# A change to a kernel

A Trainium2 kernel in Tile. Each change is traced through the code before it is run; then its result is given, and at the end why.

## The inputs

From the reference program:

~~~python
kernel_name = 'mk_adj_resnorm_d2_adj_256_fabafa'
def setup_inputs(seed: int = 0):
    np.random.seed(seed)
    _w = jnp.asarray
    def _rec_inputs():
        import jax
        import jax.numpy as jnp
        _gk = jax.random.key(seed)
        x = -0.0002928 + 1 * jax.random.normal(jax.random.fold_in(_gk, 1), (16, 1024, 256), jnp.float32)
        _a = jax.random.bernoulli(jax.random.fold_in(_gk, 2), 0.03125, (1024, 1024))
        _a = jnp.logical_or(_a, jnp.swapaxes(_a, -1, -2))
        _a = jnp.logical_or(_a, jnp.eye(1024, dtype=bool))
        _af = _a.astype(jnp.float32)
        _af = _af * jax.random.uniform(jax.random.fold_in(_gk, 3), (1024, 1024), jnp.float32, 0.05, 5.06092)
        adj = _af
        return x, adj
    x, adj = _rec_inputs()
    def _L0_gnn_setup():
        import jax, jax.numpy as jnp
        import numpy as np
        HEADS = 4
        key = jax.random.key(seed)
        k1, k2, k3 = jax.random.split(key, 3)
        B, N, C = (16, 1024, 256)
        x = jax.random.normal(k1, (B, N, C), dtype=jnp.float32)
        para = jnp.ones((1, C, 32, 32), dtype=jnp.float32)
        adj = jax.random.normal(k2, (N, N), dtype=jnp.float32)
        kv_w = jax.random.normal(k3, (C, 2 * C), dtype=jnp.float32) * 0.02
        return {'x': x, 'para': para, 'adj': adj, 'kv_w': kv_w}
    _L0_gnn_all = _L0_gnn_setup()
    _L0_gnn_in = {k: v for k, v in _L0_gnn_all.items() if k in ('para', 'kv_w', )}
    del _L0_gnn_all
    def _L1_gnn_setup():
        import jax, jax.numpy as jnp
        import numpy as np
        EPS = 1e-05
        def _batchnorm(x, gamma, beta):
            mu = jnp.mean(x, axis=0)
            var = jnp.var(x, axis=0)
            return (x - mu) * jax.lax.rsqrt(var + EPS) * gamma + beta
        key = jax.random.key(seed)
        ks = jax.random.split(key, 4)
        b, n, d, h, o = (32, 2048, 256, 512, 256)
        features = jax.random.normal(ks[0], (b, n, d), dtype=jnp.float32)
        A = jax.random.uniform(ks[1], (n, n), dtype=jnp.float32)
        lim1 = float(np.sqrt(6.0 / (d + h)))
        W1 = jax.random.uniform(ks[2], (h, d), minval=-lim1, maxval=lim1, dtype=jnp.float32)
        b1 = jnp.zeros((h,), jnp.float32)
        lim2 = float(np.sqrt(6.0 / (h + o)))
        W2 = jax.random.uniform(ks[3], (o, h), minval=-lim2, maxval=lim2, dtype=jnp.float32)
        b2 = jnp.zeros((o,), jnp.float32)
        g1 = jnp.ones((h,), jnp.float32)
        be1 = jnp.zeros((h,), jnp.float32)
        g2 = jnp.ones((o,), jnp.float32)
        be2 = jnp.zeros((o,), jnp.float32)
        return {'features': features, 'A': A, 'W1': W1, 'b1': b1, 'g1': g1, 'be1': be1, 'W2': W2, 'b2': b2, 'g2': g2, 'be2': be2}
    _L1_gnn_all = _L1_gnn_setup()
    _L1_gnn_in = {k: v for k, v in _L1_gnn_all.items() if k in ('W1', 'b1', 'g1', 'be1', 'W2', 'b2', 'g2', 'be2', )}
    del _L1_gnn_all
    return {
        "x": x,
        "adj": adj,
        "L0_gnn_para": _L0_gnn_in["para"],
        "L0_gnn_kv_w": _L0_gnn_in["kv_w"],
        "L1_gnn_W1": _L1_gnn_in["W1"],
        "L1_gnn_b1": _L1_gnn_in["b1"],
        "L1_gnn_g1": _L1_gnn_in["g1"],
        "L1_gnn_be1": _L1_gnn_in["be1"],
        "L1_gnn_W2": _L1_gnn_in["W2"],
        "L1_gnn_b2": _L1_gnn_in["b2"],
        "L1_gnn_g2": _L1_gnn_in["g2"],
        "L1_gnn_be2": _L1_gnn_in["be2"],
    }
~~~

## The kernel

This version passes the check below. Parts that the changes do not touch are left out, as marked.

~~~python
from contextlib import ExitStack
import numpy as np
import concourse.bass as bass
import concourse.tile as tile
from concourse import mybir
from concourse.masks import make_identity
from concourse._compat import with_exitstack
F32 = mybir.dt.float32
I32 = mybir.dt.int32
AF = mybir.ActivationFunctionType
ALU = mybir.AluOpType
AX = mybir.AxisListType
PSUM = bass.MemoryType.PSUM
DRAM = bass.MemoryType.DRAM
P = 128
HALF = 512
EPS = 1e-5
DEN_LIMIT = 1e25
@with_exitstack
def general_path(
    ctx: ExitStack,
    tc: tile.TileContext,
# ... lines 23 to 35 left out
):
    nc = tc.nc
    B, N, C = x.shape
    H = 4
    D = C // H
    NCH = N // P
    CC = C // P
    FH = W1.shape[0]
    HC = FH // P
    scale = float((1.0 + 1e-06) / (np.sqrt(D) + 1e-06))
    const = ctx.enter_context(tc.tile_pool(name="g_const", bufs=1))
    small = ctx.enter_context(tc.tile_pool(name="g_small", bufs=4))
    dram = ctx.enter_context(tc.tile_pool(name="g_scratch", bufs=1, space=DRAM))
    ps_s = ctx.enter_context(tc.tile_pool(name="g_ps_s", bufs=2, space=PSUM))
    ps_t = ctx.enter_context(tc.tile_pool(name="g_ps_t", bufs=2, space=PSUM))
    ps_o = ctx.enter_context(tc.tile_pool(name="g_ps_o", bufs=2, space=PSUM))
    def tile_s(name):
        return ps_s.tile([P, N], F32, tag="s", name=name)
    def tile_t(name):
        return ps_t.tile([P, HALF], F32, tag="t", name=name)
    def tile_o(name):
        return ps_o.tile([P, D], F32, tag="o", name=name)
    x1_d = [dram.tile([P, NCH, C], F32, tag=f"x1_{b}", name=f"x1_{b}") for b in range(B)]
    h_d = [dram.tile([P, HC, N], F32, tag=f"h_{b}", name=f"h_{b}") for b in range(B)]
    ident = const.tile([P, P], F32, name="ident")
    make_identity(nc, ident)
    mean_w = const.tile([P, P], F32, name="mean_w")
    nc.gpsimd.memset(mean_w, 1.0 / C)
    ones = const.tile([P, 1], F32, name="ones")
    nc.gpsimd.memset(ones, 1.0)
    mhalf = const.tile([P, NCH], F32, name="mhalf")
    nc.gpsimd.memset(mhalf, -0.5)
    def rsqrt(dst, src, eps):
        n = dst.shape[1]
        if eps:
            nc.gpsimd.tensor_scalar(dst, src, eps, None, ALU.add)
            src = dst
        nc.gpsimd.tensor_tensor(dst, src, mhalf[:, :n], ALU.pow)
    def layernorm(t, name):
        st = small.tile([P, NCH, 6], F32, tag="ln_st", name=f"st_{name}")
        mv = small.tile([P, NCH, 2], F32, tag="ln_mv", name=f"mv_{name}")
        rstd = small.tile([P, NCH], F32, tag="ln_rs", name=f"rs_{name}")
        for n in range(NCH):
            nc.vector.bn_stats(st[:, n, :], t[:, n, :])
            nc.vector.bn_aggr(mv[:, n, :], st[:, n, :])
        rsqrt(rstd, mv[:, :, 1], EPS)
        for n in range(NCH):
            nc.vector.tensor_scalar(
                t[:, n, :], t[:, n, :], mv[:, n, 0:1], rstd[:, n : n + 1], ALU.subtract, ALU.mult
            )
    cols = {}
    def load_columns():
        for name, src, k in (
            ("b1", b1, HC), ("g1", g1, HC), ("be1", be1, HC),
            ("b2", b2, CC), ("g2", g2, CC), ("be2", be2, CC),
        ):
            cols[name] = const.tile([P, k], F32, name=f"col_{name}")
            nc.gpsimd.dma_start(cols[name], src.rearrange("(k p) -> p k", p=P))
    w1T = const.tile([P, CC, FH], F32, name="w1T")
    w2T = const.tile([P, HC, C], F32, name="w2T")
    graph = ExitStack()
    adj_pool = graph.enter_context(tc.tile_pool(name="g_adj", bufs=1))
    adj_s = adj_pool.tile([P, NCH, N], F32, name="adj_s")
    with (
        tc.tile_pool(name="g_l0c", bufs=1) as l0c,
        tc.tile_pool(name="g_xp", bufs=3) as xp,
        tc.tile_pool(name="g_xTp", bufs=2) as xTp,
        tc.tile_pool(name="g_crp", bufs=1) as crp,
        tc.tile_pool(name="g_wgp", bufs=NCH) as wgp,
        tc.tile_pool(name="g_qkv", bufs=2) as qkv,
        tc.tile_pool(name="g_pp", bufs=3) as pp,
        tc.tile_pool(name="g_ptp", bufs=3) as ptp,
    ):
        para_s = l0c.tile([P, CC, N], F32, name="para_s")
        kvw_s = l0c.tile([P, CC, 2 * C], F32, name="kvw_s")
        st = {}
        def load_x(b):
            t = xp.tile([P, NCH, C], F32, tag="x", name=f"x_{b}")
            nc.sync.dma_start(t, x[b].rearrange("(n p) c -> p n c", p=P))
            st[b] = {"x": t}
# ... lines 116 to 120 left out
        def prologue(b):
# ... lines 122 to 124 left out
            def step(f, *a):
                steps.append((f, a))
            def begin():
                s["xT"] = xTp.tile([P, CC, N], F32, tag="xT", name=f"xT_{b}")
                csum = small.tile([P, NCH], F32, tag="csum", name=f"csum_{b}")
                nc.vector.tensor_reduce(csum, xt, AX.X, ALU.add)
                s["ncol"] = small.tile([P, NCH], F32, tag="ncol", name=f"ncol_{b}")
                nc.vector.tensor_scalar(s["ncol"], csum, -1.0 / C, None, ALU.mult)
            def transpose_x(c, half):
                pt = tile_t(f"pxT_{b}_{c}_{half}")
                for j in range(4):
                    nc.tensor.transpose(
                        pt[:, j * P : (j + 1) * P], xt[:, 4 * half + j, c * P : (c + 1) * P], ident
                    )
                nc.vector.tensor_copy(s["xT"][:, c, half * HALF : (half + 1) * HALF], pt)
            def row_means():
                ps = tile_s(f"pcr_{b}")
                for half in range(2):
                    hs = slice(half * HALF, (half + 1) * HALF)
                    for c in range(CC):
                        nc.tensor.matmul(
                            ps[:, hs], mean_w, s["xT"][:, c, hs], start=(c == 0), stop=(c == CC - 1)
                        )
                s["crow"] = crp.tile([P, N], F32, tag="crow", name=f"crow_{b}")
                nc.scalar.copy(s["crow"], ps)
            def weights(n):
                w = wgp.tile([P, N], F32, tag="wg", name=f"wg_{b}_{n}")
                nc.scalar.activation(w, s["crow"], AF.Abs, bias=s["ncol"][:, n : n + 1])
                nc.scalar.activation(w, w, AF.Tanh, scale=0.5)
                nc.vector.scalar_tensor_tensor(
                    w, w, 1.0, adj_s[:, n, :], op0=ALU.subtract, op1=ALU.mult
                )
                s["wg", n] = w
            def graph_mm(c, part):
                if part == 0:
                    s["pg"] = tile_s(f"pg_{b}_{c}")
                    if c == 0:
                        s["qT"] = qkv.tile([P, CC, N], F32, tag="qT", name=f"qT_{b}")
# ... lines 163 to 176 left out
            def keys(kc):
                if kc == 0:
                    s["kT"] = qkv.tile([P, CC, N], F32, tag="kT", name=f"kT_{b}")
                ps = tile_s(f"pk_{b}_{kc}")
                for c in range(CC):
                    for half in range(2):
                        hs = slice(half * HALF, (half + 1) * HALF)
                        nc.tensor.matmul(
                            ps[:, hs], kvw_s[:, c, kc * P : (kc + 1) * P], s["xT"][:, c, hs],
                            start=(c == 0), stop=(c == CC - 1),
                        )
                nc.scalar.copy(s["kT"][:, kc, :], ps)
            def values(pair):
                if pair == 0:
                    s["v"] = qkv.tile([P, NCH, C], F32, tag="v", name=f"v_{b}")
# ... lines 192 to 218 left out
        A = {}
        def scores(i):
# ... lines 221 to 230 left out
            nmax = small.tile([P, 1], F32, tag="nmax", name=f"nmax_{i}")
            nc.vector.tensor_reduce(nmax, ps, AX.X, ALU.max, negate=True)
            p = pp.tile([P, N], F32, tag="p", name=f"p_{i}")
            den = small.tile([P, 1], F32, tag="den", name=f"den_{i}")
            nc.scalar.activation(p, ps, AF.Exp, bias=nmax, scale=1.0, accum_out=den)
            rden = small.tile([P, 1], F32, tag="rden", name=f"rden_{i}")
            nc.vector.reciprocal(rden, den)
            A[i] = {"p": p, "rden": rden}
        def transpose_p(i):
            p = A[i]["p"]
            pT = ptp.tile([P, NCH, P], F32, tag="pT", name=f"pT_{i}")
            for half in range(2):
# ... lines 243 to 249 left out
                if half == 0:
                    nc.vector.tensor_copy(dst, pt)
                else:
                    nc.scalar.copy(dst, pt)
            A[i]["pT"] = pT
# ... lines 255 to 293 left out
    def transpose_weights(src, dst, rows, colsn, pool):
        t = pool.tile([P, rows // P, colsn], F32, name=f"wl_{rows}")
        nc.sync.dma_start(t, src.rearrange("(r p) c -> p r c", p=P))
        for c in range(colsn // P):
            pt = tile_t(f"pw_{rows}_{c}")
            for r in range(rows // P):
                nc.tensor.transpose(pt[:, r * P : (r + 1) * P], t[:, r, c * P : (c + 1) * P], ident)
            nc.vector.tensor_copy(dst[:, c, :], pt[:, :rows])
    bn1_st = const.tile([P, HC, 2 * B, 6], F32, name="bn1_st")
    bn2_st = const.tile([P, CC, 2 * B, 6], F32, name="bn2_st")
    with (
        tc.tile_pool(name="g_wl", bufs=1) as wl,
        tc.tile_pool(name="g_ah", bufs=1) as ah,
        tc.tile_pool(name="g_x1p", bufs=3) as x1p,
        tc.tile_pool(name="g_aggp", bufs=2) as aggp,
        tc.tile_pool(name="g_hp", bufs=2) as hp,
    ):
        transpose_weights(W1, w1T, FH, C, wl)
        transpose_weights(W2, w2T, C, FH, wl)
        rows = ah.tile([P, NCH], F32, name="rows")
        diag = ah.tile([P, NCH], F32, name="diag")
        deg = ah.tile([P, NCH], F32, name="deg")
        dinv = ah.tile([P, NCH], F32, name="dinv")
        scr = ah.tile([P, P], F32, name="scr")
        ahT = ah.tile([P, NCH, N], F32, name="ahT")
# ... lines 319 to 348 left out
        def aggregate(b):
            xt = x1p.tile([P, NCH, C], F32, tag="x1", name=f"x1l_{b}")
            nc.sync.dma_start(xt, x1_d[b])
            t = aggp.tile([P, CC, N], F32, tag="agg", name=f"agg_{b}")
# ... lines 353 to 363 left out
        def linear1(b):
            t = agg.pop(b)
            ht = hp.tile([P, HC, N], F32, tag="h", name=f"hw_{b}")
# ... lines 367 to 387 left out
    def batchnorm_coeffs(stats, gamma, k, name):
        mv = const.tile([P, k, 2], F32, name=f"{name}_mv")
        sg = const.tile([P, k], F32, name=f"{name}_sg")
        for j in range(k):
            nc.vector.bn_aggr(mv[:, j, :], stats[:, j].rearrange("p a s -> p (a s)"))
        rsqrt(sg, mv[:, :, 1], EPS)
        nc.vector.tensor_mul(sg, sg, gamma)
        return mv, sg
    with tc.tile_pool(name="g_o2p", bufs=1) as o2p:
        o2T = [
            o2p.tile([P, CC, N], F32, tag=f"o2_{b}", name=f"o2_{b}") for b in range(B)
        ]
        with tc.tile_pool(name="g_hl", bufs=3) as hl:
            mv1, sg1 = batchnorm_coeffs(bn1_st, cols["g1"], HC, "bn1")
            for b in range(B):
                ht = hl.tile([P, HC, N], F32, tag="hl", name=f"hl_{b}")
# ... lines 404 to 429 left out
        with tc.tile_pool(name="g_fin", bufs=4) as fin:
            mv2, sg2 = batchnorm_coeffs(bn2_st, cols["g2"], CC, "bn2")
            for b in range(B):
                xt = fin.tile([P, NCH, C], F32, tag="xf", name=f"xf_{b}")
# ... lines 434 to 471 left out
):
    nc = tc.nc
    B, N, C = x.shape
    H = 4
    D = C // H
    NCH = N // P
    CC = C // P
    FH = W1.shape[0]
    HC = FH // P
    scale = float((1.0 + 1e-06) / (np.sqrt(D) + 1e-06))
    const = ctx.enter_context(tc.tile_pool(name="const", bufs=1))
    small = ctx.enter_context(tc.tile_pool(name="small", bufs=4))
    dram = ctx.enter_context(tc.tile_pool(name="scratch", bufs=1, space=DRAM))
    ps_s = ctx.enter_context(tc.tile_pool(name="ps_s", bufs=2, space=PSUM))
    ps_t = ctx.enter_context(tc.tile_pool(name="ps_t", bufs=2, space=PSUM))
    ps_o = ctx.enter_context(tc.tile_pool(name="ps_o", bufs=2, space=PSUM))
    def tile_s(name):
        return ps_s.tile([P, N], F32, tag="s", name=name)
    def tile_t(name):
        return ps_t.tile([P, HALF], F32, tag="t", name=name)
    def tile_o(name):
        return ps_o.tile([P, HALF], F32, tag="o", name=name)
    x1_d = [dram.tile([P, NCH, C], F32, tag=f"x1_{b}", name=f"x1_{b}") for b in range(B)]
    c_d = [dram.tile([1, N], F32, tag=f"c_{b}", name=f"c_{b}") for b in range(B)]
    den_d = [dram.tile([2, HALF], F32, tag=f"den_{g}", name=f"den_{g}") for g in range(B * H)]
    h_d = [dram.tile([P, HC, N], F32, tag=f"h_{b}", name=f"h_{b}") for b in range(B)]
    ident = const.tile([P, P], F32, name="ident")
    make_identity(nc, ident)
    ones = const.tile([P, D], F32, name="ones")
    nc.gpsimd.memset(ones, 1.0)
    mhalf = const.tile([P, NCH], F32, name="mhalf")
    nc.gpsimd.memset(mhalf, -0.5)
    def rsqrt(dst, src, eps):
        n = dst.shape[1]
        if eps:
            nc.gpsimd.tensor_scalar(dst, src, eps, None, ALU.add)
            src = dst
        nc.gpsimd.tensor_tensor(dst, src, mhalf[:, :n], ALU.pow)
    def layernorm(t, name):
        st = small.tile([P, NCH, 6], F32, tag="ln_st", name=f"st_{name}")
        mv = small.tile([P, NCH, 2], F32, tag="ln_mv", name=f"mv_{name}")
        rstd = small.tile([P, NCH], F32, tag="ln_rs", name=f"rs_{name}")
        for n in range(NCH):
            nc.vector.bn_stats(st[:, n, :], t[:, n, :])
            nc.vector.bn_aggr(mv[:, n, :], st[:, n, :])
        rsqrt(rstd, mv[:, :, 1], EPS)
        for n in range(NCH):
            nc.vector.tensor_scalar(
                t[:, n, :], t[:, n, :], mv[:, n, 0:1], rstd[:, n : n + 1], ALU.subtract, ALU.mult
            )
    cols = {}
    def load_columns():
        for name, src, k in (
            ("b1", b1, HC), ("g1", g1, HC), ("be1", be1, HC),
            ("b2", b2, CC), ("g2", g2, CC), ("be2", be2, CC),
        ):
            cols[name] = const.tile([P, k], F32, name=f"col_{name}")
            nc.gpsimd.dma_start(cols[name], src.rearrange("(k p) -> p k", p=P))
    graph = ExitStack()
    adj_pool = graph.enter_context(tc.tile_pool(name="adj", bufs=1))
    adj_s = adj_pool.tile([P, NCH, N], F32, name="adj_s")
    with (
        tc.tile_pool(name="l0c", bufs=1) as l0c,
        tc.tile_pool(name="xp", bufs=3) as xp,
        tc.tile_pool(name="xTp", bufs=1) as xTp,
        tc.tile_pool(name="crp", bufs=1) as crp,
        tc.tile_pool(name="wgp", bufs=NCH) as wgp,
        tc.tile_pool(name="qkv", bufs=2) as qkv,
        tc.tile_pool(name="pp", bufs=4) as pp,
        tc.tile_pool(name="accp", bufs=2) as accp,
        tc.tile_pool(name="rdp", bufs=1) as rdp,
        tc.tile_pool(name="op", bufs=2) as op,
    ):
        para_s = l0c.tile([P, CC, N], F32, name="para_s")
        kvw_s = l0c.tile([P, CC, 2 * C], F32, name="kvw_s")
        r_all = l0c.tile([P, B * H, 4, 2], F32, name="r_all")
        st = {}
        def load_x(b):
            t = xp.tile([P, NCH, C], F32, tag="x", name=f"x_{b}")
            nc.sync.dma_start(t, x[b].rearrange("(n p) c -> p n c", p=P))
            st[b] = {"x": t}
        load_x(0)
        nc.sync.dma_start(adj_s, adj.rearrange("(n p) m -> p n m", p=P))
        nc.sync.dma_start(kvw_s, kv_w.rearrange("(c p) k -> p c k", p=P))
        nc.sync.dma_start(para_s, para.rearrange("o (c p) i j -> p (o c) (i j)", p=P))
        load_columns()
        def prologue(b):
            s = st[b]
            xt = s["x"]
            first, steps, side = [], [], []
            def step(f, *a):
                steps.append((f, a))
            def begin():
                s["xT"] = xTp.tile([P, CC, N], F32, tag="xT", name=f"xT_{b}")
                csum = small.tile([P, NCH], F32, tag="csum", name=f"csum_{b}")
                nc.vector.tensor_reduce(csum, xt, AX.X, ALU.add)
                s["ccol"] = small.tile([P, NCH], F32, tag="ccol", name=f"ccol_{b}")
                nc.vector.tensor_scalar(s["ccol"], csum, 1.0 / C, None, ALU.mult)
                ncol = small.tile([P, NCH], F32, tag="ncol", name=f"ncol_{b}")
                nc.vector.tensor_scalar(ncol, csum, -1.0 / C, None, ALU.mult)
                nc.sync.dma_start(c_d[b].rearrange("o (n p) -> p (o n)", p=P), ncol)
                s["crow"] = crp.tile([P, N], F32, tag="crow", name=f"crow_{b}")
                nc.sync.dma_start(s["crow"], c_d[b][0].partition_broadcast(P))
            def transpose_x(c, half):
                if c == 0 and half == 0:
                    begin()
                pt = tile_t(f"pxT_{b}_{c}_{half}")
                for j in range(4):
                    nc.tensor.transpose(
                        pt[:, j * P : (j + 1) * P], xt[:, 4 * half + j, c * P : (c + 1) * P], ident
                    )
                nc.vector.tensor_copy(s["xT"][:, c, half * HALF : (half + 1) * HALF], pt)
            def weights_abs(n):
                w = wgp.tile([P, N], F32, tag="wg", name=f"wg_{b}_{n}")
                nc.scalar.activation(w, s["crow"], AF.Abs, bias=s["ccol"][:, n : n + 1])
                s["wg", n] = w
            def weights_tanh(n):
                w = s["wg", n]
                nc.scalar.activation(w, w, AF.Tanh, scale=0.5)
                nc.vector.scalar_tensor_tensor(
                    w, w, 1.0, adj_s[:, n, :], op0=ALU.subtract, op1=ALU.mult
                )
            def graph_mm(c, half, part):
                if part == 0:
                    s["pg"] = tile_t(f"pg_{b}_{c}_{half}")
                    if c == 0 and half == 0:
                        s["qT"] = qkv.tile([P, CC, N], F32, tag="qT", name=f"qT_{b}")
                ps = s["pg"]
                hs = slice(half * HALF, (half + 1) * HALF)
                for n in (2 * part, 2 * part + 1):
                    nc.tensor.matmul(
                        ps, xt[:, n, c * P : (c + 1) * P], s["wg", n][:, hs],
                        start=(n == 0), stop=(n == NCH - 1),
                    )
                if part == 3:
                    q = s["qT"][:, c, hs]
                    nc.vector.scalar_tensor_tensor(
                        q, ps, -scale, para_s[:, c, hs], op0=ALU.mult, op1=ALU.mult
                    )
                    nc.scalar.activation(q, q, AF.Relu)
            def keys(kc, half):
                if kc == 0 and half == 0:
                    s["kT"] = qkv.tile([P, CC, N], F32, tag="kT", name=f"kT_{b}")
                ps = tile_t(f"pk_{b}_{kc}_{half}")
                hs = slice(half * HALF, (half + 1) * HALF)
                for c in range(CC):
                    nc.tensor.matmul(
                        ps, kvw_s[:, c, kc * P : (kc + 1) * P], s["xT"][:, c, hs],
                        start=(c == 0), stop=(c == CC - 1),
                    )
                nc.scalar.copy(s["kT"][:, kc, hs], ps)
            def values(pair):
                if pair == 0:
                    s["v"] = qkv.tile([P, NCH, C], F32, tag="v", name=f"v_{b}")
                pt = tile_t(f"pv_{b}_{pair}")
                for j in range(2):
                    n = 2 * pair + j
                    for c in range(CC):
                        nc.tensor.matmul(
                            pt[:, j * C : (j + 1) * C], s["xT"][:, c, n * P : (n + 1) * P],
                            kvw_s[:, c, C : 2 * C], start=(c == 0), stop=(c == CC - 1),
                        )
                nc.vector.tensor_copy(
                    s["v"][:, 2 * pair : 2 * pair + 2, :].rearrange("p n c -> p (n c)"), pt
                )
            for c in range(CC):
                for half in range(2):
                    first.append((transpose_x, (c, half)))
            for i in range(4):
                step(values, i)
                step(keys, i // 2, i % 2)
            for c in range(CC):
                for half in range(2):
                    for part in range(4):
                        step(graph_mm, c, half, part)
            for n in range(NCH):
                side.append((weights_abs, (n,)))
                side.append((weights_tanh, (n,)))
            return first, steps, side
        PAIRS = H // 2
        units = [
            (b, pr, qh, m) for b in range(B) for pr in range(PAIRS) for qh in range(2)
            for m in range(NCH)
        ]
        PER = PAIRS * 2 * NCH
        A = {}
        G = {}
        def scores(i):
            b, pr, qh, m = units[i]
            qT, kT = st[b]["qT"], st[b]["kT"]
            ps = tile_s(f"ps_{i}")
            for kh in range(2):
                for hd in range(2):
                    r = slice(hd * D, (hd + 1) * D)
                    ks = slice(m * P + kh * D, m * P + (kh + 1) * D)
                    nc.tensor.matmul(
                        ps[kh * D : (kh + 1) * D, hd * HALF : (hd + 1) * HALF], kT[r, pr, ks],
                        qT[r, pr, qh * HALF : (qh + 1) * HALF], start=True, stop=True,
                    )
            p = pp.tile([P, N], F32, tag="p", name=f"p_{i}")
            nc.scalar.activation(p, ps, AF.Exp)
            A[i] = p
        def outputs(i):
            b, pr, qh, m = units[i]
            s, p = st[b], A.pop(i)
            if m == 0:
                G[b, pr, qh] = {
                    "po": [tile_o(f"po_{i}_{kh}") for kh in range(2)],
                    "acc": accp.tile([P, N], F32, tag="acc", name=f"acc_{i}"),
                }
            g = G[b, pr, qh]
            for hd in range(2):
                h = 2 * pr + hd
                for kh in range(2):
                    r = slice(kh * D, (kh + 1) * D)
                    nc.tensor.matmul(
                        g["po"][kh][hd * D : (hd + 1) * D, :], s["v"][r, m, h * D : (h + 1) * D],
                        p[r, hd * HALF : (hd + 1) * HALF], start=(m == 0), stop=(m == NCH - 1),
                    )
            if m == 0:
                g["p0"] = p
            elif m == 1:
                nc.vector.tensor_add(g["acc"], g.pop("p0"), p)
            else:
                nc.vector.tensor_add(g["acc"], g["acc"], p)
            if m == NCH - 1:
                k = (b * PAIRS + pr) * 2 + qh
                g["oT"] = op.tile([P, HALF], F32, tag="oT", name=f"oT_{k}")
                nc.scalar.copy(g["oT"], g["po"][0])
                nc.vector.tensor_add(g["oT"], g["po"][1], g["oT"])
        def normalise(b, pr, qh):
            g = G[b, pr, qh]
            k = (b * PAIRS + pr) * 2 + qh
            den = [tile_t(f"den_{k}_{kh}") for kh in range(2)]
            for hd in range(2):
                for kh in range(2):
                    r = slice(kh * D, (kh + 1) * D)
                    nc.tensor.matmul(
                        den[kh][hd * D : (hd + 1) * D, :], ones[r, :],
                        g["acc"][r, hd * HALF : (hd + 1) * HALF], start=True, stop=True,
                    )
            row = rdp.tile([P, HALF], F32, tag="drow", name=f"drow_{k}")
            nc.scalar.copy(row, den[0])
            nc.vector.tensor_add(row, den[1], row)
            for hd in range(2):
                nc.sync.dma_start(den_d[k][hd : hd + 1, :], row[hd * D : hd * D + 1, :])
            col = small.tile([P, 4, 2], F32, tag="dcol", name=f"dcol_{k}")
            for hd in range(2):
                nc.sync.dma_start(
                    col[:, :, hd], den_d[k][hd : hd + 1, :].rearrange("o (n p) -> p (o n)", p=P)
                )
            nc.vector.reciprocal(r_all[:, k], col)
        def residual(b, pr, qh):
            g, s = G.pop((b, pr, qh)), st[b]
            k = (b * PAIRS + pr) * 2 + qh
            pt = tile_t(f"poT_{k}")
            for j in range(4):
                nc.tensor.transpose(
                    pt[:, j * P : (j + 1) * P], g["oT"][:, j * P : (j + 1) * P], ident
                )
            o = rdp.tile([P, 4, 2, D], F32, tag="o", name=f"o_{k}")
            nc.vector.tensor_mul(
                o, pt.rearrange("p (n h d) -> p n h d", h=2, d=D),
                r_all[:, k].unsqueeze(3).to_broadcast([P, 4, 2, D]),
            )
            xs = s["x"][:, 4 * qh : 4 * qh + 4, pr * P : (pr + 1) * P]
            nc.gpsimd.tensor_tensor(xs, xs, o.rearrange("p n h d -> p n (h d)"), ALU.add)
            if pr == PAIRS - 1 and qh == 1:
                layernorm(s["x"], f"l0_{b}")
                nc.gpsimd.dma_start(x1_d[b], s["x"])
                del st[b]
        def run(fs, k):
            for f, a in fs[:k]:
                f(*a)
            del fs[:k]
        FULL = {1: 4, 4: 4, 6: 4, 9: 4, 11: 4, 14: 4}
        BURST = 2
        bursts = [range(i, i + BURST) for i in range(0, len(units), BURST)]
        PERB = PER // BURST
        with tc.manual_schedule(engines={mybir.EngineType.PE}):
            load_x(1)
            first, steps, side = prologue(0)
            run(first, 4)
            while steps:
                run(side, 4)
                run(steps, 2)
            next_first, next_steps, next_side = prologue(1)
            run(next_first, 4)
            full, quarter = {}, {}
            def back(j):
                for i in bursts[j]:
                    outputs(i)
                b, pr, qh, m = units[bursts[j][-1]]
                if m == NCH - 1:
                    quarter.setdefault(j + 2, []).append((normalise, (b, pr, qh)))
                    k = j + 4
                    while k % PERB not in FULL:
                        k += 1
                    full.setdefault(k, []).append((residual, (b, pr, qh)))
            for j in range(len(bursts)):
                b, u = j // PERB, j % PERB
                for i in bursts[j]:
                    scores(i)
                run(quarter.get(j, []), 9)
                if u == 0:
                    steps, side = next_steps, next_side
                    next_first, next_steps, next_side = [], [], []
                if u == 5 and b + 2 < B:
                    load_x(b + 2)
                    next_first, next_steps, next_side = prologue(b + 2)
                run(side, 3)
                if u in FULL:
                    run(full.get(j, []), 9)
                    run(steps, FULL[u])
                    if u >= 9:
                        run(next_first, 1 if u < 12 else 2)
                if j:
                    back(j - 1)
            j = len(bursts)
            back(j - 1)
            for k in range(j, j + 8):
                run(quarter.get(k, []), 9)
                run(full.get(k, []), 9)
        top = l0c.tile([P, 2], F32, name="top")
        nc.vector.tensor_reduce(top[:, 0:1], r_all, AX.XYZ, ALU.max)
        nc.vector.tensor_reduce(top[:, 1:2], r_all, AX.XYZ, ALU.min)
        nc.vector.tensor_scalar(top[:, 0:1], top[:, 0:1], DEN_LIMIT, None, ALU.is_le)
        nc.vector.tensor_scalar(top[:, 1:2], top[:, 1:2], 1.0 / DEN_LIMIT, None, ALU.is_ge)
        pgood = tile_o("pgood")
        nc.tensor.matmul(pgood[0:1, 0:2], ones[:, 0:1], top, start=True, stop=True)
        good = l0c.tile([1, 1], F32, name="good")
        nc.vector.tensor_reduce(good, pgood[0:1, 0:2], AX.X, ALU.add)
        goodi = l0c.tile([1, 1], I32, name="goodi")
        nc.vector.tensor_copy(goodi, good)
        nc.gpsimd.dma_start(good_d, goodi)
    wt = ctx.enter_context(tc.tile_pool(name="wt", bufs=1, side="right"))
    w1T = wt.tile([P, CC, FH], F32, name="w1T")
    w2T = wt.tile([P, HC, C], F32, name="w2T")
    def transpose_weights(src, dst, rows, colsn, pool):
        t = pool.tile([P, rows // P, colsn], F32, name=f"wl_{rows}")
        nc.sync.dma_start(t, src.rearrange("(r p) c -> p r c", p=P))
        for c in range(colsn // P):
            pt = tile_t(f"pw_{rows}_{c}")
            for r in range(rows // P):
                nc.tensor.transpose(pt[:, r * P : (r + 1) * P], t[:, r, c * P : (c + 1) * P], ident)
            nc.vector.tensor_copy(dst[:, c, :], pt[:, :rows])
    bn1_st = const.tile([P, HC, 2 * B, 6], F32, name="bn1_st")
    bn2_st = const.tile([P, CC, 2 * B, 6], F32, name="bn2_st")
    with (
        tc.tile_pool(name="wl", bufs=1) as wl,
        tc.tile_pool(name="ah", bufs=1) as ah,
        tc.tile_pool(name="x1p", bufs=3) as x1p,
        tc.tile_pool(name="aggp", bufs=2) as aggp,
        tc.tile_pool(name="hp", bufs=2) as hp,
    ):
        transpose_weights(W1, w1T, FH, C, wl)
        transpose_weights(W2, w2T, C, FH, wl)
        rows = ah.tile([P, NCH], F32, name="rows")
        diag = ah.tile([P, NCH], F32, name="diag")
        deg = ah.tile([P, NCH], F32, name="deg")
        dinv = ah.tile([P, NCH], F32, name="dinv")
        scr = ah.tile([P, P], F32, name="scr")
        ahT = ah.tile([P, NCH, N], F32, name="ahT")
        for n in range(NCH):
            blk = adj_s[:, n, n * P : (n + 1) * P]
            nc.vector.tensor_add(blk, blk, ident)
            nc.vector.scalar_tensor_tensor(
                scr, blk, 1.0, ident, op0=ALU.mult, op1=ALU.mult, accum_out=diag[:, n : n + 1]
            )
            nc.vector.tensor_reduce(rows[:, n : n + 1], adj_s[:, n, :], AX.X, ALU.add)
        pcol = tile_o("pcol")
        for m in range(NCH):
            for n in range(NCH):
                nc.tensor.matmul(
                    pcol[:, m : m + 1], adj_s[:, n, m * P : (m + 1) * P], ones[:, 0:1],
                    start=(n == 0), stop=(n == NCH - 1),
                )
        nc.vector.tensor_add(deg, pcol[:, :NCH], rows)
        nc.vector.tensor_sub(deg, deg, diag)
        rsqrt(dinv, deg, 0.0)
        for n in range(NCH):
            nc.vector.tensor_scalar(adj_s[:, n, :], adj_s[:, n, :], dinv[:, n : n + 1], None, ALU.mult)
        for m in range(NCH):
            for half in range(2):
                pt = tile_t(f"pah_{m}_{half}")
                for j in range(4):
                    nc.tensor.transpose(
                        pt[:, j * P : (j + 1) * P], adj_s[:, 4 * half + j, m * P : (m + 1) * P], ident
                    )
                nc.vector.tensor_scalar(
                    ahT[:, m, half * HALF : (half + 1) * HALF], pt, dinv[:, m : m + 1], None, ALU.mult
                )
        agg = {}
        def aggregate(b):
            xt = x1p.tile([P, NCH, C], F32, tag="x1", name=f"x1l_{b}")
            nc.sync.dma_start(xt, x1_d[b])
            t = aggp.tile([P, CC, N], F32, tag="agg", name=f"agg_{b}")
            for c in range(CC):
                ps = tile_s(f"pagg_{b}_{c}")
                for m in range(NCH):
                    for half in range(2):
                        hs = slice(half * HALF, (half + 1) * HALF)
                        nc.tensor.matmul(
                            ps[:, hs], xt[:, m, c * P : (c + 1) * P], ahT[:, m, hs],
                            start=(m == 0), stop=(m == NCH - 1),
                        )
                nc.vector.tensor_copy(t[:, c, :], ps)
            agg[b] = t
        def linear1(b):
            t = agg.pop(b)
            ht = hp.tile([P, HC, N], F32, tag="h", name=f"hw_{b}")
            for k in range(HC):
                ps = tile_s(f"ph_{b}_{k}")
                for c in range(CC):
                    for half in range(2):
                        hs = slice(half * HALF, (half + 1) * HALF)
                        nc.tensor.matmul(
                            ps[:, hs], w1T[:, c, k * P : (k + 1) * P], t[:, c, hs],
                            start=(c == 0), stop=(c == CC - 1),
                        )
                nc.scalar.activation(ht[:, k, :], ps, AF.Identity, bias=cols["b1"][:, k : k + 1])
                for half in range(2):
                    nc.vector.bn_stats(
                        bn1_st[:, k, 2 * b + half, :], ht[:, k, half * HALF : (half + 1) * HALF]
                    )
            nc.gpsimd.dma_start(h_d[b], ht)
        for b in range(B):
            aggregate(b)
            if b:
                linear1(b - 1)
        linear1(B - 1)
    graph.close()
    def batchnorm_coeffs(stats, gamma, beta, k, name):
        mv = const.tile([P, k, 2], F32, name=f"{name}_mv")
        sg = const.tile([P, k], F32, name=f"{name}_sg")
        sh = const.tile([P, k], F32, name=f"{name}_sh")
        for j in range(k):
            nc.vector.bn_aggr(mv[:, j, :], stats[:, j].rearrange("p a s -> p (a s)"))
        rsqrt(sg, mv[:, :, 1], EPS)
        nc.vector.tensor_mul(sg, sg, gamma)
        nc.vector.tensor_mul(sh, mv[:, :, 0], sg)
        nc.vector.tensor_sub(sh, beta, sh)
        return sg, sh
    with (
        tc.tile_pool(name="o2p", bufs=1) as o2p,
        tc.tile_pool(name="fin", bufs=3) as fin,
    ):
        o2T = [
            o2p.tile([P, CC, N], F32, tag=f"o2_{b}", name=f"o2_{b}") for b in range(B)
        ]
        xf = {}
        def load_x1(b):
            xf[b] = fin.tile([P, NCH, C], F32, tag="xf", name=f"xf_{b}")
            nc.sync.dma_start(xf[b], x1_d[b])
        with tc.tile_pool(name="hl", bufs=2) as hl:
            sg1, sh1 = batchnorm_coeffs(bn1_st, cols["g1"], cols["be1"], HC, "bn1")
            for b in range(B):
                ht = hl.tile([P, HC, N], F32, tag="hl", name=f"hl_{b}")
                nc.sync.dma_start(ht, h_d[b])
                for k in range(HC):
                    nc.scalar.activation(
                        ht[:, k, :], ht[:, k, :], AF.Relu,
                        bias=sh1[:, k : k + 1], scale=sg1[:, k : k + 1],
                    )
                for c in range(CC):
                    ps = tile_s(f"po2_{b}_{c}")
                    for k in range(HC):
                        for half in range(2):
                            hs = slice(half * HALF, (half + 1) * HALF)
                            nc.tensor.matmul(
                                ps[:, hs], w2T[:, k, c * P : (c + 1) * P], ht[:, k, hs],
                                start=(k == 0), stop=(k == HC - 1),
                            )
                    nc.vector.tensor_scalar(
                        o2T[b][:, c, :], ps, cols["b2"][:, c : c + 1], None, ALU.add
                    )
                    for half in range(2):
                        nc.vector.bn_stats(
                            bn2_st[:, c, 2 * b + half, :],
                            o2T[b][:, c, half * HALF : (half + 1) * HALF],
                        )
                if b >= B - 3:
                    load_x1(b - (B - 3))
        sg2, sh2 = batchnorm_coeffs(bn2_st, cols["g2"], cols["be2"], CC, "bn2")
        def residual2(b):
            for c in range(CC):
                o = o2T[b][:, c, :]
                nc.scalar.activation(
                    o, o, AF.Identity, bias=sh2[:, c : c + 1], scale=sg2[:, c : c + 1]
                )
            xt = xf[b]
            st = small.tile([P, NCH, 6], F32, tag="ln_st", name=f"st_l1_{b}")
            mv = small.tile([P, NCH, 2], F32, tag="ln_mv", name=f"mv_l1_{b}")
            for pair in range(NCH // 2):
                pt = tile_t(f"pf_{b}_{pair}")
                for j in range(2):
                    n = 2 * pair + j
                    for c in range(CC):
                        nc.tensor.transpose(
                            pt[:, j * C + c * P : j * C + (c + 1) * P],
                            o2T[b][:, c, n * P : (n + 1) * P], ident,
                        )
                xs = xt[:, 2 * pair : 2 * pair + 2, :].rearrange("p n c -> p (n c)")
                nc.vector.tensor_add(xs, pt, xs)
                for n in (2 * pair, 2 * pair + 1):
                    nc.vector.bn_stats(st[:, n, :], xt[:, n, :])
                    nc.vector.bn_aggr(mv[:, n, :], st[:, n, :])
            rstd = small.tile([P, NCH], F32, tag="ln_rs", name=f"rs_l1_{b}")
            rsqrt(rstd, mv[:, :, 1], EPS)
            nmr = small.tile([P, NCH], F32, tag="ln_nm", name=f"nm_l1_{b}")
            nc.vector.scalar_tensor_tensor(
                nmr, mv[:, :, 0], -1.0, rstd, op0=ALU.mult, op1=ALU.mult
            )
            return rstd, nmr
        def finish(b, rstd, nmr):
            xt = xf.pop(b)
            for n in range(NCH):
                nc.scalar.activation(
                    xt[:, n, :], xt[:, n, :], AF.Identity,
                    bias=nmr[:, n : n + 1], scale=rstd[:, n : n + 1],
                )
            nc.gpsimd.dma_start(out[b].rearrange("(n p) c -> p n c", p=P), xt)
        before = None
# ... lines 995 to 1002 left out
def kernel_body(tc: tile.TileContext, *args):
    with tc.tile_pool(name="flag", bufs=1, space=DRAM) as flag:
        good_d = flag.tile([1, 1], I32, name="good_d")
        fast_path(tc, *args, good_d)
        good = tc.nc.values_load(good_d[0:1, 0:1], min_val=0, max_val=2 * P)
        with tc.If(good < 2 * P):
            general_path(tc, *args)
_INS = [
# ... lines 1011 to 1013 left out
_OUTS = [((16, 1024, 256), "float32")]
def kernel(**inputs):
# ... lines 1016 to 1022 left out
    for name in _INS:
        a = _np.ascontiguousarray(inputs[name])
        arrays[f"in_{name}_dram"] = a
        args.append(nc.dram_tensor(f"in_{name}_dram", a.shape, _mybir.dt.from_np(a.dtype), kind="ExternalInput").ap())
    for i, (shape, dtype) in enumerate(_OUTS):
        dt = _mybir.dt.from_np(_np.dtype(dtype))
        args.append(nc.dram_tensor(f"out_{i}_dram", shape, dt, kind="ExternalOutput").ap())
# ... lines 1030 to 1034 left out
~~~

## The check

Each version is built for the chip and then run in the instruction-level simulator with its race detector on. The run must end, and the outputs must be finite and agree with the reference within bounds. A version can fail by a data race, a semaphore race, a deadlock, NaN or inf, wrong values, a read of memory that it has not written, or a refusal by the build. The simulator fills memory that was never written with NaN and refuses most reads of bytes that still belong to an earlier tile. Tile gives a tile its slot at its first write; tiles of one tag take their slots in the order in which the code first writes them, while other ready work may be reordered; a deadlock over slots is found when the kernel is built.

## Change 1, to the kernel above

~~~diff
--- before.py
+++ after.py
@@ -720,10 +720,11 @@
                 nc.sync.dma_start(
                     col[:, :, hd], den_d[k][hd : hd + 1, :].rearrange("o (n p) -> p (o n)", p=P)
                 )
-            nc.vector.reciprocal(r_all[:, k], col)
+            g["col"] = col
         def residual(b, pr, qh):
             g, s = G.pop((b, pr, qh)), st[b]
             k = (b * PAIRS + pr) * 2 + qh
+            nc.vector.reciprocal(r_all[:, k], g["col"])
             pt = tile_t(f"poT_{k}")
             for j in range(4):
                 nc.tensor.transpose(
@@ -744,7 +745,7 @@
             for f, a in fs[:k]:
                 f(*a)
             del fs[:k]
-        FULL = {1: 4, 4: 4, 6: 4, 9: 4, 11: 4, 14: 4}
+        FULL = {0: 4, 4: 4, 6: 4, 8: 4, 10: 4, 12: 4}
         BURST = 2
         bursts = [range(i, i + BURST) for i in range(0, len(units), BURST)]
         PERB = PER // BURST
@@ -764,7 +765,7 @@
                 b, pr, qh, m = units[bursts[j][-1]]
                 if m == NCH - 1:
                     quarter.setdefault(j + 2, []).append((normalise, (b, pr, qh)))
-                    k = j + 4
+                    k = j + 5
                     while k % PERB not in FULL:
                         k += 1
                     full.setdefault(k, []).append((residual, (b, pr, qh)))
@@ -779,14 +780,15 @@
                 if u == 5 and b + 2 < B:
                     load_x(b + 2)
                     next_first, next_steps, next_side = prologue(b + 2)
-                run(side, 3)
+                if j:
+                    back(j - 1)
                 if u in FULL:
                     run(full.get(j, []), 9)
                     run(steps, FULL[u])
-                    if u >= 9:
-                        run(next_first, 1 if u < 12 else 2)
-                if j:
-                    back(j - 1)
+                    if u >= 10:
+                        run(next_first, 2)
+                else:
+                    run(side, 4)
             j = len(bursts)
             back(j - 1)
             for k in range(j, j + 8):
~~~

### Trace

1. The hunks, in order.
- `normalise`: `nc.vector.reciprocal(r_all[:, k], col)` becomes `g["col"] = col`. This touches tag `dcol` (pool `small`, 4 slots, [128,4,2] F32) and `r_all`.
- `residual`: the reciprocal now runs here from `g["col"]`, before the `poT` transposes.
- `FULL`: keys go from 1,4,6,9,11,14 to 0,4,6,8,10,12, still 4 steps each.
- `back`: the earliest residual goes from `j + 4` to `j + 5`.
- Main loop: `back(j - 1)` moves ahead of the FULL work; `side` goes from 3 items every burst to 4 items on non-FULL bursts; `next_first` runs 2 items when a FULL `u` is at least 10.

2. Moved reciprocal. Does `g["col"]` exist at the read, and does `dcol` survive until then? `normalise` uses `g = G[b, pr, qh]`, the dict that `residual` later pops. PER is 32 units and PERB is 16 bursts, so groups end at `u` = 3, 7, 11, 15. Normalise is queued at +2, giving u = 5, 9, 13 and 1 of the next period. Residual at +5 gives 8, 12, 16 (u=0) and 20 (u=4). Every one is already a FULL key, so the `while` never advances. Each residual comes 3 bursts after its normalise, and normalises are 4 apart, so one `dcol` is live against 4 slots. The two column DMAs write all of `col[:, :, 0]` and `col[:, :, 1]` before the read. The operands are the same SBUF F32 ones on the Vector engine. `tensor_mul` reads `r_all[:, k]` after the reciprocal in code, and Tile tracks that dependency, so the new position supplies the value it needs.

3. Step counts. `steps` holds 8 values/keys plus 2·2·4 = 16 `graph_mm`, 24 in all; six FULL visits of 4 give 24. u=0 and u=4 take the values/keys; u=6, 8, 10, 12 each take one whole (c, half) with parts 0 to 3. An open `pg` therefore never spans another `tile_t` user.

4. Are the weights present at the first `graph_mm`? `side` holds 16 items. Non-FULL bursts u=1, 2, 3, 5 take 4 each, finishing n=7 at u=5. At u=6 parts 0 to 3 read `s["wg", 0]` through `s["wg", 7]`, all created. The 8 `wg` slots belonged to the previous batch, whose last `graph_mm` was at the preceding u=12 (or in the opening loop), ahead of u=1 here. No slot cycle arises.

5. Transposed x. For b=0, `prologue(2)` is made at u=5, and `next_first` has 4 items: 2 at u=10 and 2 at u=12. At the next u=0, `values` and `keys` therefore find a full `xT`. Batch 1's were run before the loop. `xTp` has one slot: `xT_2` is first written at u=10, after the `xT_1` readers (values, keys) at u=0 and u=4. `crow_2` is written in `begin` at u=10, after `weights_abs` of batch 1 finishes at u=5. Both single slots have their releases earlier in PE and code order.

6. The early visit at u=0 is the delicate one. `v_{b+1}` takes the slot of `v_{b-1}` (2 buffers); does a reader of `v_{b-1}` come later on PE? At u=0 of period b, `back(j - 1)` issues the last burst's outputs of batch b-1. With `back` moved up, those matmuls precede `run(steps, FULL[u])`, which holds `values(0)`. The hand order of PE thus places the last readers first, and the copy into `v` can wait for them. Had `back` stayed below, PE could have waited on a release behind itself; the move closes that. `kT_{b+1}` at u=0 reuses `kT_{b-1}`, whose scores ended at the prior u=15. `qT_{b+1}` at u=6 is later still. At j=0 there is no `back`, and two slots suffice.

7. `oT` has 2 slots, and `back` now precedes `residual`. Group 0's `oT` is written at iteration u=4 and read at u=8. At u=8 group 1's `oT` is created first, so two are live; then residual 0 releases one. At u=12 group 2 takes it, then residual 1 runs. At u=0 group 3 is created before residual 2, at the next u=4 the following group before residual 3. The peak is exactly 2, and each third writer finds its releasing transpose already issued one visit earlier.

8. `acc` (2 slots): a group's first write is at iterations u=1, 5, 9, 13, and the previous group's normalise runs in `quarter` ahead of `back` in those iterations. `p` (4 slots): scores at j hold two, outputs of j-1 two; burst j-2 was consumed an iteration earlier. `po` uses both `o` buffers, freed by the copy and add at m=7 before the next m=0. PSUM pools keep 4+2+2 banks.

9. `x` (3 slots): `load_x(b + 2)` at u=5 reuses `x_{b-1}`. Its last residual, layernorm and store come at u=4 (15+5=20), one burst earlier in code. `del st[b]` also happens there, after the last outputs at u=0 and residual 2 at u=0. On the sync queue the load's wait depends on earlier den and column DMAs, not on DMAs queued behind it.

10. Tail: len(bursts) is 256. Burst 251 puts its residual at 256, run first in `range(256, 264)`; its normalise was at 253. Burst 255 gets normalise 257 and residual 260, both inside. At b=14 no prologue is made, so b=15 gets empty lists. All 64 slices of `r_all` are written before `top` reduces them.

11. `tile_t` order on PE: at u=8 one `poT`, then one `pg`; at u=5 two `den`. Consumers are the Vector and Scalar engines with inputs issued earlier. `poT` waits on the reciprocal, whose DMA chain starts from `row` three bursts back. Arithmetic and accumulation order are unchanged, so values should be too. `outputs`, `scores` and `prologue` are printed for the fast path in full.

12. No fault is found. The riskiest new access is the write of `v_{b+1}` at u=0 into the slot last read by outputs of batch b-1; `back(j - 1)` ahead of `run(steps, FULL[u])` closes it. The exactly full `oT` pair is next. The forecast is a pass, with a slot deadlock as the leftover risk.

Verdict before the run: it passes the check (chance of passing: 90 in 100).

### Result

The version passed the check.

## Why change 1 passed

A near version deadlocked:

~~~text
DeadlockException: Deadlock detected!
Tile x_3_1331 (needed by I-1332, InstDMACopy from kernel.py::551) is waiting for a slot of tag 'x' of pool 'xp' (bufs=3); all of that tag's slots are held by x_0_233, x_1_252, x_2_650.
Tile v_2_1070 (needed by I-1076, InstTensorCopy from kernel.py::634) is waiting for a slot of tag 'v' of pool 'qkv' (bufs=2); all of that tag's slots are held by v_0_296, v_1_455.
Tile pk_2_0_1_1088 (needed by I-1089, InstMatmult from kernel.py::618) is waiting for a slot of tag 't' of pool 'ps_t' (bufs=2); all of that tag's slots are held by pv_2_0_1071, pv_2_1_1082.
[cut]
~~~

From that version to this one:

~~~diff
--- before.py
+++ after.py
@@ -781,4 +781,6 @@
                     load_x(b + 2)
                     next_first, next_steps, next_side = prologue(b + 2)
+                if j:
+                    back(j - 1)
                 if u in FULL:
                     run(full.get(j, []), 9)
@@ -788,6 +790,4 @@
                 else:
                     run(side, 4)
-                if j:
-                    back(j - 1)
             j = len(bursts)
             back(j - 1)
~~~

The place most easily broken is burst `u` 0, newly a key of `FULL`. There `run(steps, FULL[u])` issues `values(0)`, `keys(0, 0)`, `values(1)` and `keys(0, 1)` of batch b+1, and tag `v` has two slots, so `v_2` needs the slot of `v_0`. The last readers of `v_0` are the matmuls of `outputs` in burst 15, issued by `back(j - 1)` at j = 16. PE is under `tc.manual_schedule`, so it keeps code order. With `back(j - 1)` ahead of `run(steps, ...)`, the release comes first.

The near version called `back(j - 1)` at the end of the iteration, and its message shows the cycle. `v_2_1070` waits while `v_0_296` and `v_1_455` hold the slots. Its copies cannot drain `pv_2_0_1071` and `pv_2_1_1082`, so the matmul into `pk_2_0_1_1088` stalls PE ahead of the outputs that would free `v_0`. `x_3_1331` likely waits as a consequence, since `x_0` is released only after the residual of that same group.

The original kernel also called `back` last, but its first key was 1: the outputs of burst 15 were issued at the end of `u` 0, before `values`.

The deciding rule comes from the code and the message: on a hand-ordered engine, a slot's last reader must precede work that needs the slot.

The trace in hindsight. Step 6 decided it: it names `v_{b+1}` against `v_{b-1}` and says that with `back` left below "PE could have waited on a release behind itself", which the near version's run shows. One false phrase stands in step 11: "`poT` waits on the reciprocal". The transposes into `pt` read `g["oT"]` and `ident`; it is `tensor_mul` that reads `r_all[:, k]`, so only the release of `pt` depends on the reciprocal. The conclusion survives. The recounts hold: residuals at 8, 12, 16 and 20, 24 steps in six visits, 16 side items in `u` 1, 2, 3 and 5, 256 bursts and 64 slices. No deciding step rests on left-out lines. The pass settles the leftover slot-deadlock doubt, including the full `oT` pair, for the build; a chip run is not run.

To carry over. When work that first writes a rotating tile moves to an earlier burst under a hand-ordered PE schedule, check that the matmuls last reading the tile whose slot it takes are issued before it.
